# A change to a kernel

A Trainium2 kernel in raw Bass. Each change is traced through the code before it is run; then its result is given, and at the end why.

## The inputs

From the reference program:

~~~python
kernel_name = 'mk_xattn_ffn_d1_seqx_r8_160c64'
~~~

The reference program's inputs, by name, type and shape:

~~~text
x: float32 [4, 256, 256]
ctx_1024: float32 [4, 256, 128]
L0_xattn_Wq: float32 [128, 128]
L0_xattn_bq: float32 [128]
L0_xattn_Wk: float32 [128, 128]
L0_xattn_bk: float32 [128]
L0_ffn_gate_w: float32 [8, 256]
L0_ffn_w_gate: float32 [8, 128, 256]
L0_ffn_w_up: float32 [8, 128, 256]
L0_ffn_w_down: float32 [8, 256, 128]
L0_ffn_sh_gate: float32 [256, 256]
L0_ffn_sh_up: float32 [256, 256]
L0_ffn_sh_down: float32 [256, 256]
L0_ffn_se_gate_w: float32 [1, 256]
~~~

## The kernel

This version passes the check below. Parts that the changes do not touch are left out, as marked.

~~~python
from contextlib import ExitStack
import numpy as np
import concourse.bass as bass
from concourse import mybir
P = 128
B = 4
L = 256
D = 128
E = 8
LT = L // P
KT = L // P
HB = 2
HT = HB * LT
N = HB * L
UNITS = E + 2
R = E + 2
WU = 3 * KT * P
EPS = 1e-5
WARM = 8
SPLIT0 = 4
SLOTS = 4
ROWS = 32
RSQRT_SEED = float(0x5F1FFFF9)
RSQRT_STEPS = 9
RSQRT_A, RSQRT_B = 0.703952253, 2.38924456
# ... lines 26 to 29 left out
ALU = mybir.AluOpType
ACT = mybir.ActivationFunctionType
AX = mybir.AxisListType
def xattn_moe_kernel(nc, proj, x, router, ffn, out):
    with ExitStack() as ctx:
        def sb(name, shape, dt=F32):
            return ctx.enter_context(nc.sbuf_tensor(name, shape, dt))
        def sem(name):
            return ctx.enter_context(nc.semaphore(name))
        bank = [ctx.enter_context(nc.psum_tensor(f"bank{i}", [P, 512], F32)) for i in range(8)]
        gate_ps, comb_ps = bank[0], bank[2]
        acc_ps = bank[3:5]
# ... lines 42 to 46 left out
        ffn_hi = sb("ffn_hi", [P, UNITS, WU], F32R)
        ffn_lo = sb("ffn_lo", [P, UNITS, WU], F32R)
# ... lines 49 to 63 left out
        xcT = sb("xcT", [P, HB, KT, L])
        xcT_hi = sb("xcT_hi", [P, HB, KT, L], F32R)
        xcT_lo = sb("xcT_lo", [P, HB, KT, L], F32R)
# ... lines 67 to 70 left out
        probT_hi = sb("probT_hi", [P, HB, KT, L], F32R)
        probT_lo = sb("probT_lo", [P, HB, KT, L], F32R)
# ... lines 73 to 77 left out
        x1T = sb("x1T", [P, KT, B * L])
# ... lines 79 to 95 left out
        weighted = sb("weighted", [P, N])
        act_sb = sb("act_sb", [P, N])
        act_hi = sb("act_hi", [P, 2, N], F32R)
        act_lo = sb("act_lo", [P, 2, N], F32R)
# ... lines 100 to 108 left out
        warm_ready, mean_ready = sem("warm_ready"), sem("mean_ready")
        qk_ready, q_stored, k_stored = sem("qk_ready"), sem("q_stored"), sem("k_stored")
        xc_ready = [sem(f"xc_ready{b}") for b in range(B)]
        xcT_ready, xcT_hi_ready = sem("xcT_ready"), sem("xcT_hi_ready")
        energy_ready, nmax_ready, exp_ready = sem("energy_ready"), sem("nmax_ready"), sem("exp_ready")
        prob_ready, probT_ready, probT_hi_ready = sem("prob_ready"), sem("probT_ready"), sem("probT_hi_ready")
        xcT_stored = sem("xcT_stored")
        xcT_lo_ready, probT_lo_ready, nmean_ready = sem("xcT_lo_ready"), sem("probT_lo_ready"), sem("nmean_ready")
        xm_ready, x1_ready = sem("xm_ready"), sem("x1_ready")
        mean2_ready, x1c_ready, rsqrt_step = sem("mean2_ready"), sem("x1c_ready"), sem("rsqrt_step")
        xn_ready = [sem("xn_ready0"), sem("xn_ready1")]
        xnT_ready, xnT_hi_ready, xnT_lo_ready = sem("xnT_ready"), sem("xnT_hi_ready"), sem("xnT_lo_ready")
        x1T_ready, x1T_stored = sem("x1T_ready"), sem("x1T_stored")
        score_ready, margin_ready, tanh_ready = sem("score_ready"), sem("margin_ready"), sem("tanh_ready")
        comb_ready, combT_ready, combT_stored = sem("comb_ready"), sem("combT_ready"), sem("combT_stored")
        rows_stored = sem("rows_stored")
        comb_in = [sem(f"comb_in{e}") for e in range(E + 1)]
        cb_ready, gate_ready, up_ready, down_ready = (sem("cb_ready"), sem("gate_ready"), sem("up_ready"),
                                                      sem("down_ready"))
        sums_ready = sem("sums_ready")
        silu_ready, weighted_ready, act_ready = sem("silu_ready"), sem("weighted_ready"), sem("act_ready")
        act_hi_ready, act_lo_ready = sem("act_hi_ready"), sem("act_lo_ready")
        out_ready, out_stored = sem("out_ready"), sem("out_stored")
# ... lines 132 to 136 left out
        Q_BANK = [bank[3], bank[0], bank[3]]
        K_BANK = [bank[4], bank[2], bank[4]]
        UP_BANK = [bank[1], bank[7]] + [bank[2 - g % 2] for g in range(2, 2 * UNITS)]
        E_BANK = [bank[6], bank[1], bank[3], bank[4]]
        XCT_BANK = [bank[5], bank[0], bank[7], bank[5]]
        PT_BANK = [bank[7], bank[2], bank[4], bank[5]]
        XM_BANK = [bank[5], bank[0], bank[5], bank[6]]
        XNT_BANK = [bank[6], bank[1], bank[7], bank[5]]
        X1T_BANK = [bank[7], bank[2], bank[6], bank[7]]
        SCORE_BANK = [bank[5], bank[5]]
        COMBT_BANK = [bank[6], bank[6]]
        PIECES = [[(0, 0, N), (1, 0, N)], [(0, 0, N), (1, 0, L), (1, L, N)]]
        CTX = [(0, L), (L, N), (N, B * L)]
        def rsqrt_steps(norm, h, n):
            return (2 * h + norm - 1) * RSQRT_STEPS + n
        def tiles(ps):
            return ps[:, :].rearrange("p (t n) -> p t n", t=2)
        def scores_of(h):
            return SCORE_BANK[h][:, 0:HT * 2 * R].rearrange("p (t r) -> p t r", t=HT)
        def w_of(w, g, kind, k):
            c = (kind * KT + k) * P
            return w[:, g % UNITS, c:c + P]
        block = ctx.enter_context(nc.Block())
        @block.sync
        def _(sp):
            for i, (c0, c1) in enumerate(((0, C0 + L), (C0 + L, C0 + N), (C0 + N, C0 + B * L))):
                if i == 2:
                    sp.dma_start(router_sb[:], router).then_inc(router_in, 16)
                sp.dma_start(proj_sb[:, c0:c1], proj[:, c0:c1]).then_inc(proj_in[i], 16)
            for u in range(UNITS):
                if u >= SLOTS:
                    sp.wait_ge(ffn_split, u - SLOTS + 1)
                sp.dma_start(ffn_sb[:, u % SLOTS, :], ffn[u]).then_inc(ffn_in[u], 16)
                if u == SLOTS + 1:
                    sp.wait_ge(rows_stored, 1)
                    for e in range(1, E + 1):
                        sp.dma_start(comb_all[:, e, :], comb_rows[ROWS + e:ROWS + e + 1, 0:1, :]
                                     .broadcast_to([1, P, N])).then_inc(comb_in[e], 16)
            sp.wait_ge(rows_stored, 2)
            for e in range(E + 1):
                sp.wait_ge(weighted_ready, e + 1 if e < E else UNITS)
                sp.dma_start(comb_all[:, e, :], comb_rows[ROWS + e:ROWS + e + 1, 1:2, :]
                             .broadcast_to([1, P, N])).then_inc(comb_in[e], 16)
            done = 0
            for h in range(2):
                for k, c0, c1 in PIECES[h]:
                    done += 1
                    sp.wait_ge(out_ready, done)
                    sp.dma_start(out[k, :, h * N + c0:h * N + c1],
                                 x1T[:, k, h * N + c0:h * N + c1]).then_inc(out_stored, 16)
            sp.wait_ge(out_stored, 16 * done)
        @block.gpsimd
        def _(pool):
            def center(b):
                pool.wait_ge(mean_ready, b + 1)
                for i in range(b * LT, (b + 1) * LT):
                    last = pool.tensor_scalar(xc[:, i, :], x_sb[:, i, :], mv[:, i, 0:1], None, ALU.subtract)
                last.then_inc(xc_ready[b], 1)
            def store_xcT_lo(b):
                pool.wait_ge(xcT_stored, b + 1)
                pool.tensor_tensor(xcT_lo[:, b % HB], xcT[:, b % HB], xcT_hi[:, b % HB].bitcast(F32),
                                   ALU.subtract).then_inc(xcT_lo_ready, 1)
            def demean(b):
                pool.wait_ge(mean2_ready, b + 1)
                for i in range(b * LT, (b + 1) * LT):
                    last = pool.tensor_scalar(xn[:, i, :], x1[:, i, :], mv2[:, i, 0:1], None, ALU.subtract)
                last.then_inc(x1c_ready, 1)
            pool.memset(zeros[:], 0.0).then_inc(pool_step, 1)
            pool.wait_ge(pool_step, 1)
            pool.affine_select(out=ident[:], in_=zeros[:], compare_op=ALU.not_equal, fill=1.0, base=0,
                               pattern=[[-1, P]], channel_multiplier=1)
            pool.iota(iota8[:], pattern=[[0, HT], [1, E]], base=0, channel_multiplier=0,
                      allow_small_or_imprecise_dtypes=True).then_inc(const_ready, 1)
            pool.memset(select[:].bitcast(F32), 0.0)
            pool.memset(comb_parts[:].bitcast(F32), 0.0).then_inc(pool_step, 1)
            pool.wait_ge(pool_step, 2)
            for base in (0, -(E + 1)):
                pool.affine_select(out=select[:], in_=select[:], compare_op=ALU.not_equal, fill=1.0, base=base,
                                   pattern=[[0, P]], channel_multiplier=1).then_inc(pool_step, 1)
                pool.wait_ge(pool_step, 3 if base == 0 else 4)
            center(0)
            center(1)
            store_xcT_lo(0)
            pool.wait_ge(router_in, 16)
            pool.tensor_copy(router_parts[:, :, 0], router_sb[:]).then_inc(pool_step, 1)
            pool.wait_ge(pool_step, 5)
            pool.tensor_tensor(router_parts[:, :, 1], router_sb[:], router_parts[:, :, 0].bitcast(F32),
                               ALU.subtract).then_inc(router_split, 1)
            center(2)
            store_xcT_lo(1)
            demean(0)
            for u in range(UNITS):
                pool.wait_ge(ffn_hi_ready, u + 1)
                pool.tensor_tensor(ffn_lo[:, u, :], ffn_sb[:, u % SLOTS, :], ffn_hi[:, u, :].bitcast(F32),
                                   ALU.subtract).then_inc(ffn_split, 1)
                if u == 0:
                    store_xcT_lo(2)
                    store_xcT_lo(3)
                elif u == 6:
                    demean(2)
        @block.scalar
        def _(act):
# ... lines 239 to 241 left out
            def store(dst, bias, i, ps, stored, which):
                cols = slice(*CTX[i])
                act.wait_ge(qk_ready, 2 * i + which + 1)
                act.activation(dst[:, cols], ps[:, 0:CTX[i][1] - CTX[i][0]], ACT.Identity,
                               bias=bias).then_inc(stored, 1)
            def store_q(i):
                store(qT, bq, i, Q_BANK[i], q_stored, 0)
            def store_k(i):
                store(kT, bk, i, K_BANK[i], k_stored, 1)
            def split_hi(u):
                act.wait_ge(ffn_in[u], 16)
                act.copy(ffn_hi[:, u, :], ffn_sb[:, u % SLOTS, :]).then_inc(ffn_hi_ready, 1)
            def store_xcT(b):
                act.wait_ge(xcT_ready, b + 1)
                if b >= HB:
                    act.wait_ge(xm_ready, b - HB + 1)
                act.copy(xcT_hi[:, b % HB], tiles(XCT_BANK[b])).then_inc(xcT_hi_ready, 1)
            def store_plain_xcT(b):
                act.wait_ge(xcT_ready, b + 1)
                if b >= HB:
                    act.wait_ge(xcT_lo_ready, b - HB + 1)
                act.copy(xcT[:, b % HB], tiles(XCT_BANK[b])).then_inc(xcT_stored, 1)
            def load_table(func):
                act.activation(unread[:], unread_in[:], func)
            def exps(b):
                act.wait_ge(nmax_ready, b + 1)
                for t in range(LT):
                    i = b * LT + t
                    last = act.activation(pexp[:, b, t, :], tiles(E_BANK[b])[:, t, :], ACT.Exp,
                                          bias=nmax[:, i:i + 1], accum_out=psums[:, i:i + 1])
                last.then_inc(exp_ready, 1)
            def store_probT(b):
                act.wait_ge(probT_ready, b + 1)
                act.copy(probT_hi[:, b % HB], tiles(PT_BANK[b])).then_inc(probT_hi_ready, 1)
            def center(b):
                act.wait_ge(nmean_ready, 1)
                for t in range(LT):
                    last = act.activation(xc[:, b * LT + t, :], x_sb[:, b * LT + t, :], ACT.Identity,
                                          bias=nmean[:, t:t + 1])
                last.then_inc(xc_ready[b], 1)
            def scale_xn(b):
                act.wait_ge(x1c_ready, b // HB + 1)
                act.wait_ge(rsqrt_step, rsqrt_steps(2, b // HB, RSQRT_STEPS))
                for i in range(b * LT, (b + 1) * LT):
                    last = act.activation(xn[:, i, :], xn[:, i, :], ACT.Copy, scale=rstd2[:, i:i + 1])
                last.then_inc(xn_ready[0], 1)
            def store_xnT_hi(b):
                act.wait_ge(xnT_ready, b + 1)
                act.copy(xnT_hi[:, :, b * L:(b + 1) * L], tiles(XNT_BANK[b])).then_inc(xnT_hi_ready, 1)
            def store_x1T(b):
                act.wait_ge(x1T_ready, b + 1)
                act.copy(x1T[:, :, b * L:(b + 1) * L], tiles(X1T_BANK[b])).then_inc(x1T_stored, 1)
            def routing_tanh(h):
                act.wait_ge(margin_ready, h + 1)
                act.activation(tanh_sb[:], margin[:], ACT.Tanh, scale=0.5).then_inc(tanh_ready, 1)
            def store_combT(h):
                act.wait_ge(combT_ready, h + 1)
                act.copy(combT[:], COMBT_BANK[h][:, :]).then_inc(combT_stored, 1)
            def store_rows(h):
                act.wait_ge(combT_ready, h + 1)
                rows = slice(ROWS, ROWS + E + 1)
                act.copy(comb_rows[rows, h, :], COMBT_BANK[h][rows, :]).then_inc(rows_stored, 1)
            act.wait_ge(warm_ready, 1)
            load_table(ACT.Exp)
# ... lines 306 to 308 left out
            store_xcT(0)
            store_plain_xcT(0)
            exps(0)
            exps(1)
            store_probT(0)
            store_xcT(1)
            store_probT(1)
            store_plain_xcT(1)
            store_q(2)
            store_k(2)
            split_hi(0)
            center(3)
            split_hi(1)
            for b in (2, 3):
                store_xcT(b)
                store_plain_xcT(b)
            scale_xn(0)
            for b in range(HB):
                store_xnT_hi(b)
            for b in range(HB, B):
                exps(b)
            split_hi(2)
            load_table(ACT.Silu)
            between = {0: [(store_x1T, 0), (store_x1T, 1), (routing_tanh, 0), (store_probT, 2), (store_probT, 3),
                           (store_combT, 0), (store_rows, 0),
                           (split_hi, 3)],
                       4: [(scale_xn, 2)],
                       5: [(store_xnT_hi, 2), (store_xnT_hi, 3), (store_x1T, 2)],
                       6: [(store_x1T, 3), (routing_tanh, 1)], 8: [(store_rows, 1)]}
            for g in range(2 * UNITS):
                act.wait_ge(gate_ready, g + 1)
                if g >= 2:
                    act.wait_ge(weighted_ready, g - 1)
                act.activation(silu_sb[:, g % 2, :], gate_ps[:, :], ACT.Silu).then_inc(silu_ready, 1)
                if g == 0:
                    for step, i in between[0]:
                        step(i)
                act.wait_ge(act_ready, g + 1)
                if g >= 2:
                    act.wait_ge(down_ready, g - 1)
                act.copy(act_hi[:, g % 2, :], act_sb[:]).then_inc(act_hi_ready, 1)
                if g:
                    for step, i in between.get(g, []):
                        step(i)
                if SPLIT0 + g < UNITS:
                    split_hi(SPLIT0 + g)
        @block.vector
        def _(dve):
            count = [0]
            def then(ins):
                count[0] += 1
                ins.then_inc(dve_step, 1)
                dve.wait_ge(dve_step, count[0])
            def rsqrt(norm, h, first=0, last=RSQRT_STEPS):
                n0, n1 = h * HT, (h + 1) * HT
                var = (mv, mv2)[norm - 1][:, n0:n1, 1]
                y = (rstd, rstd2)[norm - 1][:, n0:n1]
                v, s, t = veps[:, n0:n1], seed[:, n0:n1], yy[:, n0:n1]
                for n in range(first, last):
                    if n == 0:
                        dve.wait_ge((mean_ready, mean2_ready)[norm - 1], (h + 1) * HB)
                    else:
                        dve.wait_ge(rsqrt_step, rsqrt_steps(norm, h, n))
                    a, c = ((-RSQRT_A, RSQRT_A * RSQRT_B), (-0.5, 1.5))[n // 3 == 2]
                    if n == 0:
                        step = dve.tensor_scalar(v, var, EPS, None, ALU.add)
                    elif n == 1:
                        step = dve.tensor_scalar(s, v.bitcast(I32), 1, None, ALU.logical_shift_right)
                    elif n == 2:
                        step = dve.tensor_scalar(y.bitcast(I32), s, -1.0, RSQRT_SEED, ALU.mult, ALU.add)
                    elif n % 3 == 0:
                        step = dve.scalar_tensor_tensor(t, y, a, y, ALU.mult, ALU.mult)
                    elif n % 3 == 1:
                        step = dve.tensor_tensor(t, t, v, ALU.mult)
                    else:
                        step = dve.scalar_tensor_tensor(y, t, c, y, ALU.add, ALU.mult)
                    step.then_inc(rsqrt_step, 1)
            def moments(src, st, m, b):
                for i in range(b * LT, (b + 1) * LT):
                    last = dve.bn_stats(st[:, i, :], src[:, i, :])
                then(last)
                for i in range(b * LT, (b + 1) * LT):
                    last = dve.bn_aggr(m[:, i, :], st[:, i, :])
                return last
            def norm1_moments(b):
                dve.wait_ge(x_in[b], 16)
                moments(x_sb, stats, mv, b).then_inc(mean_ready, 1)
            def norm1_nmean(b):
                dve.wait_ge(mean_ready, b + 1)
                dve.tensor_scalar(nmean[:], mv[:, b * LT:(b + 1) * LT, 0], -1.0, None,
                                  ALU.mult).then_inc(nmean_ready, 1)
            def row_max(b):
                dve.wait_ge(energy_ready, b + 1)
                dve.reduce_max(nmax[:, b * LT:(b + 1) * LT], tiles(E_BANK[b]), AX.X,
                               negate=True).then_inc(nmax_ready, 1)
            def normalise(b):
                dve.wait_ge(exp_ready, b + 1)
                then(dve.reciprocal(rsum[:, b * LT:(b + 1) * LT], psums[:, b * LT:(b + 1) * LT]))
                for t in range(LT):
                    i = b * LT + t
                    last = dve.tensor_scalar(pexp[:, b, t, :], pexp[:, b, t, :], rsum[:, i:i + 1], None, ALU.mult)
                last.then_inc(prob_ready, 1)
            def store_probT_lo(b):
                dve.wait_ge(probT_hi_ready, b + 1)
                dve.tensor_tensor(probT_lo[:, b % HB], tiles(PT_BANK[b]), probT_hi[:, b % HB].bitcast(F32),
                                  ALU.subtract).then_inc(probT_lo_ready, 1)
            def add_attention(b):
                dve.wait_ge(rsqrt_step, rsqrt_steps(1, b // HB, RSQRT_STEPS))
                dve.wait_ge(xm_ready, b + 1)
                for t in range(LT):
                    i = b * LT + t
                    last = dve.scalar_tensor_tensor(x1[:, i, :], tiles(XM_BANK[b])[:, t, :], rstd[:, i:i + 1],
                                                    x_sb[:, i, :], ALU.mult, ALU.add)
                last.then_inc(x1_ready, 1)
            def norm2_moments(b):
                dve.wait_ge(x1_ready, b + 1)
                moments(x1, stats2, mv2, b).then_inc(mean2_ready, 1)
            def norm2(b):
                dve.wait_ge(rsqrt_step, rsqrt_steps(2, b // HB, RSQRT_STEPS))
                for i in range(b * LT, (b + 1) * LT):
                    last = dve.tensor_scalar(xn[:, i, :], x1[:, i, :], mv2[:, i, 0:1], rstd2[:, i:i + 1],
                                             ALU.subtract, ALU.mult)
                last.then_inc(xn_ready[1], 1)
            def store_xnT_lo(b):
                dve.wait_ge(xnT_hi_ready, b + 1)
                cols = slice(b * L, (b + 1) * L)
                dve.tensor_tensor(xnT_lo[:, :, cols], tiles(XNT_BANK[b]), xnT_hi[:, :, cols].bitcast(F32),
                                  ALU.subtract).then_inc(xnT_lo_ready, 1)
            def top_two(h):
                dve.wait_ge(score_ready, h + 1)
                then(dve.tensor_reduce(score[:], scores_of(h).rearrange("p t (i r) -> p t r i", i=2), AX.X, ALU.add))
                for t in range(HT):
                    dve.max(top[:, t, :], score[:, t, 0:E])
                then(dve.tensor_copy(margin[:, :, 1], score[:, :, E]))
                dve.tensor_tensor(margin[:, :, 0], top[:, :, 0], top[:, :, 1],
                                  ALU.subtract).then_inc(margin_ready, 1)
                for t in range(HT):
                    last = dve.max_index(topi[:, t, :], top[:, t, :], score[:, t, 0:E])
                then(last)
            def combine(h):
                comb = comb_parts[:, :, ROWS:ROWS + E + 1].bitcast(F32)
                for i, pick in enumerate((pick0, pick1)):
                    last = dve.tensor_tensor(pick[:], iota8[:], topi[:, :, i:i + 1].broadcast_to([P, HT, E]),
                                             ALU.is_equal)
                then(last)
                then(dve.tensor_tensor(differ[:], pick0[:], pick1[:], ALU.subtract))
                dve.wait_ge(tanh_ready, h + 1)
                then(dve.tensor_scalar(share[:], tanh_sb[:, :, 0], 0.5, 0.5, ALU.mult, ALU.add))
                dve.tensor_scalar(comb[:, :, E], tanh_sb[:, :, 1], 0.5, 0.5, ALU.mult, ALU.add)
                then(dve.tensor_tensor(differ[:], differ[:], share[:].rearrange("p (t i) -> p t i", i=1)
                                       .broadcast_to([P, HT, E]), ALU.mult))
                last = dve.tensor_tensor(comb[:, :, 0:E], differ[:], pick1[:], ALU.add)
                if h == 0:
                    then(last)
                    then(dve.tensor_copy(comb_parts[:, :, 0:E + 1], comb))
                    last = dve.tensor_tensor(comb_parts[:, :, E + 1:2 * (E + 1)], comb,
                                             comb_parts[:, :, 0:E + 1].bitcast(F32), ALU.subtract)
                last.then_inc(comb_ready, 1)
            def finish(h, pieces):
                dve.wait_ge(x1T_stored, (h + 1) * HB)
                for k, c0, c1 in pieces:
                    if k == 0:
                        dve.wait_ge(sums_ready, h + 1)
                    else:
                        dve.wait_ge(down_ready, (h + 1) * UNITS)
                    rows = x1T[:, k, h * N + c0:h * N + c1]
                    dve.tensor_tensor(rows, acc_ps[k][:, c0:c1], rows, ALU.add).then_inc(out_ready, 1)
            dve.memset(unread_in[:], 0.0)
            dve.memset(warm[:], 0.0).then_inc(warm_ready, 1)
            for b in range(B):
                norm1_moments(b)
            norm1_nmean(3)
            row_max(0)
            rsqrt(1, 0, 0, 2)
            row_max(1)
            rsqrt(1, 0, 2, 3)
            normalise(0)
            rsqrt(1, 0, 3, 4)
            normalise(1)
            rsqrt(1, 0, 4, 7)
            store_probT_lo(0)
            rsqrt(1, 0, 7)
            store_probT_lo(1)
            for b in range(HB):
                add_attention(b)
                norm2_moments(b)
            rsqrt(2, 0)
            norm2(1)
            row_max(2)
# ... lines 498 to 501 left out
                normalise(b)
            dve.wait_ge(const_ready, 1)
            top_two(0)
            combine(0)
            store_probT_lo(2)
            store_probT_lo(3)
            after_act = {1: [(add_attention, 2)], 2: [(norm2_moments, 2)], 3: [(rsqrt, 2, 1, 0, 3)],
                         4: [(norm2, 3)], 7: [(combine, 1)]}
            after_lo = {0: [(rsqrt, 1, 1)], 1: [(add_attention, 3)], 2: [(norm2_moments, 3)],
                        3: [(rsqrt, 2, 1, 3)],
                        5: [(store_xnT_lo, 2), (store_xnT_lo, 3)], 6: [(top_two, 1)]}
            for g in range(2 * UNITS):
                dve.wait_ge(silu_ready, g + 1)
                if g == 0:
                    dve.wait_ge(cb_ready, 1)
                    weights = comb_ps[:, :]
                else:
                    e = min(g % UNITS, E)
                    dve.wait_ge(comb_in[e], 16 * (1 + (g >= UNITS and e > 0)))
                    weights = comb_all[:, e, :]
                dve.tensor_tensor(weighted[:], weights, silu_sb[:, g % 2, :], ALU.mult).then_inc(weighted_ready, 1)
                dve.wait_ge(weighted_ready, g + 1)
                dve.wait_ge(up_ready, g + 1)
                dve.tensor_tensor(act_sb[:], UP_BANK[g][:, :], weighted[:], ALU.mult).then_inc(act_ready, 1)
                for step, *args in after_act.get(g, []):
                    step(*args)
                dve.wait_ge(act_hi_ready, g + 1)
                dve.tensor_tensor(act_lo[:, g % 2, :], act_sb[:], act_hi[:, g % 2, :].bitcast(F32),
                                  ALU.subtract).then_inc(act_lo_ready, 1)
                for step, *args in after_lo.get(g, []):
                    step(*args)
                if g == UNITS:
                    finish(0, PIECES[0])
            finish(1, PIECES[1])
        @block.tensor
        def _(pe):
            def project(i):
                c0, c1 = CTX[i]
                pe.wait_ge(proj_in[i], 16)
                for w, ps, stored in ((wqT, Q_BANK[i], q_stored), (wkT, K_BANK[i], k_stored)):
                    if i == HB:
                        pe.wait_ge(stored, 1)
                    pe.matmul(ps[:, 0:c1 - c0], w, ctxT[:, c0:c1], start=True, stop=True).then_inc(qk_ready, 1)
            def transpose4(dst, src):
                for k in range(KT):
                    for t in range(LT):
                        last = pe.transpose(dst[:, k, t * P:(t + 1) * P], src[:, t, k * P:(k + 1) * P], ident[:])
                return last
            def energy(b):
                pe.wait_ge(q_stored, min(b, HB) + 1)
                pe.wait_ge(k_stored, min(b, HB) + 1)
                for t in range(LT):
                    n = b * L + t * P
                    last = pe.matmul(tiles(E_BANK[b])[:, t, :], qT[:, n:n + P], kT[:, b * L:(b + 1) * L],
                                     start=True, stop=True)
                last.then_inc(energy_ready, 1)
            def transpose_xc(b):
                pe.wait_ge(xc_ready[b], 1)
                transpose4(tiles(XCT_BANK[b]), xc[:, b * LT:(b + 1) * LT, :]).then_inc(xcT_ready, 1)
            def transpose_prob(b):
                pe.wait_ge(prob_ready, b + 1)
                transpose4(tiles(PT_BANK[b]), pexp[:, b]).then_inc(probT_ready, 1)
            def attend(b):
                for x_part, p_part, ready in ((xcT_hi, probT_hi, (xcT_hi_ready, probT_hi_ready)),
                                              (xcT_lo, probT_hi, (xcT_lo_ready,)),
                                              (xcT_hi, probT_lo, (probT_lo_ready,))):
                    for part in ready:
                        pe.wait_ge(part, b + 1)
                    for t in range(LT):
                        for k in range(KT):
                            last = pe.matmul(tiles(XM_BANK[b])[:, t, :], x_part[:, b % HB, k, t * P:(t + 1) * P],
                                             p_part[:, b % HB, k, :], start=(x_part is xcT_hi and p_part is
                                                                             probT_hi and t == 0 and k == 0),
                                             stop=(p_part is probT_lo and t == LT - 1 and k == KT - 1))
                last.then_inc(xm_ready, 1)
            def warm_up(n):
                for _ in range(n):
                    pe.matmul(comb_ps[:, :], warm[:, 0:P], warm[:], start=True, stop=True)
            def transpose_xn(b):
                pe.wait_ge(xn_ready[b % HB], b // HB + 1)
                transpose4(tiles(XNT_BANK[b]), xn[:, b * LT:(b + 1) * LT, :]).then_inc(xnT_ready, 1)
            def transpose_x1(b):
                transpose4(tiles(X1T_BANK[b]), x1[:, b * LT:(b + 1) * LT, :]).then_inc(x1T_ready, 1)
            def route(h):
                pe.wait_ge(router_split, 1)
                pe.wait_ge(xcT_stored, 4)
                pe.wait_ge(xnT_lo_ready, (h + 1) * HB)
                for t in range(HT):
                    cols = slice(h * N + t * P, h * N + (t + 1) * P)
                    parts = [(a, k) for k in range(KT) for a in (xnT_lo, xnT_hi)]
                    for i, (a, k) in enumerate(parts):
                        last = pe.matmul(scores_of(h)[:, t, :], a[:, k, cols],
                                         router_parts[:, k].rearrange("p i r -> p (i r)"),
                                         start=(i == 0), stop=(i == len(parts) - 1))
                last.then_inc(score_ready, 1)
            def transpose_comb(h):
                pe.wait_ge(comb_ready, h + 1)
                for t in range(HT):
                    last = pe.transpose(COMBT_BANK[h][:, t * P:(t + 1) * P], comb_parts[:, t, :].bitcast(F32),
                                        ident[:])
                last.then_inc(combT_ready, 1)
            def weights_of_tokens():
                pe.wait_ge(combT_stored, 1)
                pe.wait_ge(x1T_stored, 2)
                pe.matmul(comb_ps[:, :], select[:], combT[:], start=True, stop=True).then_inc(cb_ready, 1)
            def hidden(g, kind, ps):
                cols = slice(g // UNITS * N, (g // UNITS + 1) * N)
                pe.wait_ge(xnT_hi_ready, (g // UNITS + 1) * HB)
                parts = [(w, a, k) for w, a in ((ffn_hi, xnT_hi), (ffn_lo, xnT_hi), (ffn_hi, xnT_lo))
                         for k in range(KT)]
                for i, (w, a, k) in enumerate(parts):
                    if i == 4:
                        pe.wait_ge(xnT_lo_ready, (g // UNITS + 1) * HB)
                    last = pe.matmul(ps[:, :], w_of(w, g, kind, k), a[:, k, cols],
                                     start=(i == 0), stop=(i == len(parts) - 1))
                return last
            def down(g):
                if g == 0:
                    pe.wait_ge(exp_ready, 3)
                    pe.wait_ge(probT_lo_ready, 3)
                if g == UNITS:
                    pe.wait_ge(out_ready, len(PIECES[0]))
                for parts, ready in ((((ffn_hi, act_hi), (ffn_lo, act_hi)), act_hi_ready),
                                     (((ffn_hi, act_lo),), act_lo_ready)):
                    pe.wait_ge(ready, g + 1)
                    for k in range(KT):
                        for w, a in parts:
                            last = pe.matmul(acc_ps[k][:, :], w_of(w, g, 2, k), a[:, g % 2, :],
                                             start=(g % UNITS == 0 and w is ffn_hi and a is act_hi),
                                             stop=(g % UNITS == UNITS - 1 and a is act_lo))
                        if k == 0 and g % UNITS == UNITS - 1 and parts[0][1] is act_lo:
                            last.then_inc(sums_ready, 1)
                last.then_inc(down_ready, 1)
            def before_second(step, b):
                if (step, b) == (transpose_prob, 2):
                    pe.wait_ge(exp_ready, 4)
                elif (step, b) == (transpose_prob, 3):
                    pe.wait_ge(margin_ready, 1)
                elif (step, b) == (transpose_xc, 2):
                    pe.wait_ge(probT_lo_ready, 1)
                elif (step, b) == (transpose_xc, 3):
                    pe.wait_ge(x1_ready, 1)
                elif (step, b) == (attend, 2):
                    pe.wait_ge(probT_lo_ready, 4)
                elif (step, b) == (attend, 3):
                    pe.wait_ge(rows_stored, 1)
                elif (step, b) == (transpose_xn, 2):
                    pe.wait_ge(act_ready, 2)
                elif (step, b) == (transpose_xn, 3):
                    pe.wait_ge(x1_ready, 3)
                elif (step, b) == (transpose_x1, 2):
                    pe.wait_ge(x1_ready, 4)
                elif (step, b) == (transpose_x1, 3):
                    pe.wait_ge(xnT_lo_ready, 3)
                elif (step, b) == (transpose_comb, 1):
                    pe.wait_ge(x1T_stored, 3)
# ... lines 658 to 663 left out
            energy(0)
            energy(1)
            project(2)
            transpose_prob(0)
            transpose_xc(1)
            transpose_prob(1)
            pe.wait_ge(xcT_stored, 1)
            attend(0)
            pe.wait_ge(xcT_stored, 2)
            attend(1)
            for b in (2, 3):
                before_second(transpose_xc, b)
                transpose_xc(b)
            energy(2)
            energy(3)
            warm_up(WARM)
            transpose_xn(0)
            transpose_xn(1)
            pe.wait_ge(xcT_stored, 3)
            transpose_x1(0)
            transpose_x1(1)
            between = {1: [(attend, 2), (attend, 3)],
                       5: [(transpose_xn, 2), (transpose_xn, 3), (transpose_x1, 2)],
                       6: [(transpose_x1, 3), (route, 1)], 8: [(transpose_comb, 1)]}
            for g in range(2 * UNITS):
                if g < UNITS:
                    pe.wait_ge(ffn_split, g + 1)
                if g >= 1:
                    pe.wait_ge(silu_ready, g)
                if g == 1:
                    before_second(transpose_prob, 2)
                    transpose_prob(2)
                    before_second(transpose_prob, 3)
                    transpose_prob(3)
                hidden(g, 0, gate_ps).then_inc(gate_ready, 1)
                if g == 0:
                    route(0)
                if g == 1:
                    transpose_comb(0)
                    pe.wait_ge(x1T_stored, 1)
                elif g == 2:
                    pe.wait_ge(act_ready, 1)
                    pe.wait_ge(weighted_ready, 1)
                elif g >= 3:
                    pe.wait_ge(act_ready, g - 1)
                hidden(g, 1, UP_BANK[g]).then_inc(up_ready, 1)
                if g == 1:
                    weights_of_tokens()
# ... lines 712 to 717 left out
def kernel(x, ctx_1024, L0_xattn_Wq, L0_xattn_bq, L0_xattn_Wk, L0_xattn_bk, L0_ffn_gate_w, L0_ffn_w_gate,
# ... lines 719 to 721 left out
    def rows(a):
        return np.asarray(a, dtype=np.float32)
# ... lines 724 to 728 left out
    def hidden_blocks(experts, shared):
        w = np.concatenate([rows(experts), rows(shared).reshape(2, P, L)], axis=0)
        return w.reshape(UNITS, P, KT, P).transpose(0, 3, 2, 1).reshape(UNITS, P, KT * P)
# ... lines 732 to 737 left out
    args = [nc.dram_tensor(name, a.shape, F32, kind="ExternalInput").ap() for name, a in arrays.items()]
    out = nc.dram_tensor("out", (KT, P, B * L), F32, kind="ExternalOutput").ap()
# ... lines 740 to 743 left out
~~~

## The check

Each version is built for the chip and then run in the instruction-level simulator with its race detector on. The run must end, and the outputs must be finite and agree with the reference within bounds. A version can fail by a data race, a semaphore race, a deadlock, NaN or inf, wrong values, a read of memory that it has not written, or a refusal by the build. The simulator fills memory that was never written with NaN and refuses most reads of bytes that still belong to an earlier tile.

## Change 1, to the kernel above

~~~diff
--- before.py
+++ after.py
@@ -112,8 +112,9 @@
         xcT_ready, xcT_hi_ready = sem("xcT_ready"), sem("xcT_hi_ready")
         energy_ready, nmax_ready, exp_ready = sem("energy_ready"), sem("nmax_ready"), sem("exp_ready")
         prob_ready, probT_ready, probT_hi_ready = sem("prob_ready"), sem("probT_ready"), sem("probT_hi_ready")
-        xcT_stored = sem("xcT_stored")
-        xcT_lo_ready, probT_lo_ready, nmean_ready = sem("xcT_lo_ready"), sem("probT_lo_ready"), sem("nmean_ready")
+        xcT_stored = {b: sem(f"xcT_stored{b}") for b in (0, 2, 3)}
+        xcT_lo_ready = [sem(f"xcT_lo_ready{b}") for b in range(B)]
+        probT_lo_ready, nmean_ready = sem("probT_lo_ready"), sem("nmean_ready")
         xm_ready, x1_ready = sem("xm_ready"), sem("x1_ready")
         mean2_ready, x1c_ready, rsqrt_step = sem("mean2_ready"), sem("x1c_ready"), sem("rsqrt_step")
         xn_ready = [sem("xn_ready0"), sem("xn_ready1")]
@@ -145,6 +146,8 @@
         X1T_BANK = [bank[7], bank[2], bank[6], bank[7]]
         SCORE_BANK = [bank[5], bank[5]]
         COMBT_BANK = [bank[6], bank[6]]
+        def columns(g):
+            return [slice(0, N)] if g < 2 * UNITS - 1 else [slice(0, L), slice(L, N)]
         PIECES = [[(0, 0, N), (1, 0, N)], [(0, 0, N), (1, 0, L), (1, L, N)]]
         CTX = [(0, L), (L, N), (N, B * L)]
         def rsqrt_steps(norm, h, n):
@@ -156,6 +159,12 @@
         def w_of(w, g, kind, k):
             c = (kind * KT + k) * P
             return w[:, g % UNITS, c:c + P]
+        def store_out(engine, h, pieces):
+            for i in pieces:
+                k, c0, c1 = PIECES[h][i]
+                engine.wait_ge(out_ready, h * len(PIECES[0]) + i + 1)
+                engine.dma_start(out[k, :, h * N + c0:h * N + c1],
+                                 x1T[:, k, h * N + c0:h * N + c1]).then_inc(out_stored, 16)
         block = ctx.enter_context(nc.Block())
         @block.sync
         def _(sp):
@@ -177,14 +186,9 @@
                 sp.wait_ge(weighted_ready, e + 1 if e < E else UNITS)
                 sp.dma_start(comb_all[:, e, :], comb_rows[ROWS + e:ROWS + e + 1, 1:2, :]
                              .broadcast_to([1, P, N])).then_inc(comb_in[e], 16)
-            done = 0
             for h in range(2):
-                for k, c0, c1 in PIECES[h]:
-                    done += 1
-                    sp.wait_ge(out_ready, done)
-                    sp.dma_start(out[k, :, h * N + c0:h * N + c1],
-                                 x1T[:, k, h * N + c0:h * N + c1]).then_inc(out_stored, 16)
-            sp.wait_ge(out_stored, 16 * done)
+                store_out(sp, h, range(0, len(PIECES[h]), 1 + h))
+            sp.wait_ge(out_stored, 16 * (len(PIECES[0]) + len(PIECES[1])))
         @block.gpsimd
         def _(pool):
             def center(b):
@@ -193,9 +197,9 @@
                     last = pool.tensor_scalar(xc[:, i, :], x_sb[:, i, :], mv[:, i, 0:1], None, ALU.subtract)
                 last.then_inc(xc_ready[b], 1)
             def store_xcT_lo(b):
-                pool.wait_ge(xcT_stored, b + 1)
+                pool.wait_ge(xcT_stored[b], 1)
                 pool.tensor_tensor(xcT_lo[:, b % HB], xcT[:, b % HB], xcT_hi[:, b % HB].bitcast(F32),
-                                   ALU.subtract).then_inc(xcT_lo_ready, 1)
+                                   ALU.subtract).then_inc(xcT_lo_ready[b], 1)
             def demean(b):
                 pool.wait_ge(mean2_ready, b + 1)
                 for i in range(b * LT, (b + 1) * LT):
@@ -223,7 +227,6 @@
             pool.tensor_tensor(router_parts[:, :, 1], router_sb[:], router_parts[:, :, 0].bitcast(F32),
                                ALU.subtract).then_inc(router_split, 1)
             center(2)
-            store_xcT_lo(1)
             demean(0)
             for u in range(UNITS):
                 pool.wait_ge(ffn_hi_ready, u + 1)
@@ -259,8 +262,8 @@
             def store_plain_xcT(b):
                 act.wait_ge(xcT_ready, b + 1)
                 if b >= HB:
-                    act.wait_ge(xcT_lo_ready, b - HB + 1)
-                act.copy(xcT[:, b % HB], tiles(XCT_BANK[b])).then_inc(xcT_stored, 1)
+                    act.wait_ge(xcT_lo_ready[b - HB], 1)
+                act.copy(xcT[:, b % HB], tiles(XCT_BANK[b])).then_inc(xcT_stored[b], 1)
             def load_table(func):
                 act.activation(unread[:], unread_in[:], func)
             def exps(b):
@@ -313,7 +316,6 @@
             store_probT(0)
             store_xcT(1)
             store_probT(1)
-            store_plain_xcT(1)
             store_q(2)
             store_k(2)
             split_hi(0)
@@ -327,11 +329,10 @@
                 store_xnT_hi(b)
             for b in range(HB, B):
                 exps(b)
-            split_hi(2)
             load_table(ACT.Silu)
-            between = {0: [(store_x1T, 0), (store_x1T, 1), (routing_tanh, 0), (store_probT, 2), (store_probT, 3),
+            between = {0: [(routing_tanh, 0), (store_x1T, 0), (store_x1T, 1), (store_probT, 2), (store_probT, 3),
                            (store_combT, 0), (store_rows, 0),
-                           (split_hi, 3)],
+                           (split_hi, 2), (split_hi, 3)],
                        4: [(scale_xn, 2)],
                        5: [(store_xnT_hi, 2), (store_xnT_hi, 3), (store_x1T, 2)],
                        6: [(store_x1T, 3), (routing_tanh, 1)], 8: [(store_rows, 1)]}
@@ -343,15 +344,17 @@
                 if g == 0:
                     for step, i in between[0]:
                         step(i)
-                act.wait_ge(act_ready, g + 1)
                 if g >= 2:
                     act.wait_ge(down_ready, g - 1)
-                act.copy(act_hi[:, g % 2, :], act_sb[:]).then_inc(act_hi_ready, 1)
+                for i, cols in enumerate(columns(g)):
+                    act.wait_ge(act_ready, g + 1 + i)
+                    act.copy(act_hi[:, g % 2, cols], act_sb[:, cols]).then_inc(act_hi_ready, 1)
                 if g:
                     for step, i in between.get(g, []):
                         step(i)
                 if SPLIT0 + g < UNITS:
                     split_hi(SPLIT0 + g)
+            store_out(act, 1, range(1, len(PIECES[1]), 2))
         @block.vector
         def _(dve):
             count = [0]
@@ -408,6 +411,10 @@
                     i = b * LT + t
                     last = dve.tensor_scalar(pexp[:, b, t, :], pexp[:, b, t, :], rsum[:, i:i + 1], None, ALU.mult)
                 last.then_inc(prob_ready, 1)
+            def store_xcT_lo(b):
+                dve.wait_ge(xcT_hi_ready, b + 1)
+                dve.tensor_tensor(xcT_lo[:, b % HB], tiles(XCT_BANK[b]), xcT_hi[:, b % HB].bitcast(F32),
+                                  ALU.subtract).then_inc(xcT_lo_ready[b], 1)
             def store_probT_lo(b):
                 dve.wait_ge(probT_hi_ready, b + 1)
                 dve.tensor_tensor(probT_lo[:, b % HB], tiles(PT_BANK[b]), probT_hi[:, b % HB].bitcast(F32),
@@ -487,7 +494,9 @@
             normalise(1)
             rsqrt(1, 0, 4, 7)
             store_probT_lo(0)
-            rsqrt(1, 0, 7)
+            rsqrt(1, 0, 7, 8)
+            store_xcT_lo(1)
+            rsqrt(1, 0, 8)
             store_probT_lo(1)
             for b in range(HB):
                 add_attention(b)
@@ -505,9 +514,10 @@
             combine(0)
             store_probT_lo(2)
             store_probT_lo(3)
-            after_act = {1: [(add_attention, 2)], 2: [(norm2_moments, 2)], 3: [(rsqrt, 2, 1, 0, 3)],
+            rsqrt(1, 1, 0, 3)
+            after_act = {0: [(rsqrt, 1, 1, 3, 6)], 1: [(add_attention, 2)], 2: [(norm2_moments, 2)], 3: [(rsqrt, 2, 1, 0, 3)],
                          4: [(norm2, 3)], 7: [(combine, 1)]}
-            after_lo = {0: [(rsqrt, 1, 1)], 1: [(add_attention, 3)], 2: [(norm2_moments, 3)],
+            after_lo = {0: [(rsqrt, 1, 1, 6)], 1: [(add_attention, 3)], 2: [(norm2_moments, 3)],
                         3: [(rsqrt, 2, 1, 3)],
                         5: [(store_xnT_lo, 2), (store_xnT_lo, 3)], 6: [(top_two, 1)]}
             for g in range(2 * UNITS):
@@ -522,12 +532,15 @@
                 dve.tensor_tensor(weighted[:], weights, silu_sb[:, g % 2, :], ALU.mult).then_inc(weighted_ready, 1)
                 dve.wait_ge(weighted_ready, g + 1)
                 dve.wait_ge(up_ready, g + 1)
-                dve.tensor_tensor(act_sb[:], UP_BANK[g][:, :], weighted[:], ALU.mult).then_inc(act_ready, 1)
+                for cols in columns(g):
+                    dve.tensor_tensor(act_sb[:, cols], UP_BANK[g][:, cols], weighted[:, cols],
+                                      ALU.mult).then_inc(act_ready, 1)
                 for step, *args in after_act.get(g, []):
                     step(*args)
-                dve.wait_ge(act_hi_ready, g + 1)
-                dve.tensor_tensor(act_lo[:, g % 2, :], act_sb[:], act_hi[:, g % 2, :].bitcast(F32),
-                                  ALU.subtract).then_inc(act_lo_ready, 1)
+                for i, cols in enumerate(columns(g)):
+                    dve.wait_ge(act_hi_ready, g + 1 + i)
+                    dve.tensor_tensor(act_lo[:, g % 2, cols], act_sb[:, cols], act_hi[:, g % 2, cols].bitcast(F32),
+                                      ALU.subtract).then_inc(act_lo_ready, 1)
                 for step, *args in after_lo.get(g, []):
                     step(*args)
                 if g == UNITS:
@@ -562,11 +575,13 @@
                 pe.wait_ge(prob_ready, b + 1)
                 transpose4(tiles(PT_BANK[b]), pexp[:, b]).then_inc(probT_ready, 1)
             def attend(b):
-                for x_part, p_part, ready in ((xcT_hi, probT_hi, (xcT_hi_ready, probT_hi_ready)),
-                                              (xcT_lo, probT_hi, (xcT_lo_ready,)),
-                                              (xcT_hi, probT_lo, (probT_lo_ready,))):
-                    for part in ready:
-                        pe.wait_ge(part, b + 1)
+                pe.wait_ge(xcT_hi_ready, b + 1)
+                pe.wait_ge(probT_hi_ready, b + 1)
+                for x_part, p_part in ((xcT_hi, probT_hi), (xcT_lo, probT_hi), (xcT_hi, probT_lo)):
+                    if x_part is xcT_lo:
+                        pe.wait_ge(xcT_lo_ready[b], 1)
+                    elif p_part is probT_lo:
+                        pe.wait_ge(probT_lo_ready, b + 1)
                     for t in range(LT):
                         for k in range(KT):
                             last = pe.matmul(tiles(XM_BANK[b])[:, t, :], x_part[:, b % HB, k, t * P:(t + 1) * P],
@@ -584,7 +599,7 @@
                 transpose4(tiles(X1T_BANK[b]), x1[:, b * LT:(b + 1) * LT, :]).then_inc(x1T_ready, 1)
             def route(h):
                 pe.wait_ge(router_split, 1)
-                pe.wait_ge(xcT_stored, 4)
+                pe.wait_ge(xcT_stored[3], 1)
                 pe.wait_ge(xnT_lo_ready, (h + 1) * HB)
                 for t in range(HT):
                     cols = slice(h * N + t * P, h * N + (t + 1) * P)
@@ -621,16 +636,19 @@
                     pe.wait_ge(probT_lo_ready, 3)
                 if g == UNITS:
                     pe.wait_ge(out_ready, len(PIECES[0]))
-                for parts, ready in ((((ffn_hi, act_hi), (ffn_lo, act_hi)), act_hi_ready),
-                                     (((ffn_hi, act_lo),), act_lo_ready)):
-                    pe.wait_ge(ready, g + 1)
+                for c, cols in enumerate(columns(g)):
+                    pe.wait_ge(act_hi_ready, g + 1 + c)
                     for k in range(KT):
-                        for w, a in parts:
-                            last = pe.matmul(acc_ps[k][:, :], w_of(w, g, 2, k), a[:, g % 2, :],
-                                             start=(g % UNITS == 0 and w is ffn_hi and a is act_hi),
-                                             stop=(g % UNITS == UNITS - 1 and a is act_lo))
-                        if k == 0 and g % UNITS == UNITS - 1 and parts[0][1] is act_lo:
-                            last.then_inc(sums_ready, 1)
+                        for w in (ffn_hi, ffn_lo):
+                            pe.matmul(acc_ps[k][:, cols], w_of(w, g, 2, k), act_hi[:, g % 2, cols],
+                                      start=(g % UNITS == 0 and w is ffn_hi), stop=False)
+                for k in range(KT):
+                    for c, cols in enumerate(columns(g)):
+                        pe.wait_ge(act_lo_ready, g + 1 + c)
+                        last = pe.matmul(acc_ps[k][:, cols], w_of(ffn_hi, g, 2, k), act_lo[:, g % 2, cols],
+                                         start=False, stop=(g % UNITS == UNITS - 1 and cols.stop == N))
+                    if k == 0 and g % UNITS == UNITS - 1:
+                        last.then_inc(sums_ready, 1)
                 last.then_inc(down_ready, 1)
             def before_second(step, b):
                 if (step, b) == (transpose_prob, 2):
@@ -667,9 +685,9 @@
             transpose_prob(0)
             transpose_xc(1)
             transpose_prob(1)
-            pe.wait_ge(xcT_stored, 1)
+            pe.wait_ge(xcT_stored[0], 1)
             attend(0)
-            pe.wait_ge(xcT_stored, 2)
+            pe.wait_ge(xcT_lo_ready[1], 1)
             attend(1)
             for b in (2, 3):
                 before_second(transpose_xc, b)
@@ -679,7 +697,7 @@
             warm_up(WARM)
             transpose_xn(0)
             transpose_xn(1)
-            pe.wait_ge(xcT_stored, 3)
+            pe.wait_ge(xcT_stored[2], 1)
             transpose_x1(0)
             transpose_x1(1)
             between = {1: [(attend, 2), (attend, 3)],
@@ -688,13 +706,13 @@
             for g in range(2 * UNITS):
                 if g < UNITS:
                     pe.wait_ge(ffn_split, g + 1)
-                if g >= 1:
-                    pe.wait_ge(silu_ready, g)
                 if g == 1:
                     before_second(transpose_prob, 2)
                     transpose_prob(2)
                     before_second(transpose_prob, 3)
                     transpose_prob(3)
+                if g >= 1:
+                    pe.wait_ge(silu_ready, g)
                 hidden(g, 0, gate_ps).then_inc(gate_ready, 1)
                 if g == 0:
                     route(0)
~~~

### Trace

1. Hunks in order.
- `xcT_stored` becomes a dict with keys 0, 2, 3; `xcT_lo_ready` becomes one semaphore per batch.
- `columns(g)`: one slice 0:512, two slices of 256 only at g = 19.
- `store_out(engine, h, pieces)`: output DMAs from `x1T`; SP takes h=0 pieces 0, 1 and h=1 pieces 0, 2.
- Pool: per-batch semaphores; `store_xcT_lo(1)` removed.
- ACT: `store_plain_xcT(1)` removed; `split_hi(2)` moved into `between[0]`; `routing_tanh(0)` moved ahead of `store_x1T`; `act_hi` copy per column slice; ACT issues h=1 piece 1.
- DVE: new `store_xcT_lo(1)` reads `XCT_BANK[1]` = bank0; `rsqrt(1,0)` and `rsqrt(1,1)` split; `act_sb`, `act_lo` per slice.
- PE: waits in `attend`, `route`, `down` rewritten; `silu_ready` wait moved below the g=1 transposes.

2. Semaphore keys. `xcT_stored[b]` is used for b = 0, 2, 3 in pool and ACT, and as [0], [2], [3] on PE. Key 1 never appears. `store_plain_xcT(2)` waits `xcT_lo_ready[0]` (pool), `store_plain_xcT(3)` waits `xcT_lo_ready[1]` (DVE). Each semaphore gets exactly one increment. Five semaphores are added.

3. New DVE read of bank0. The operands are one PSUM input, one SBUF input and an F32R SBUF output; the Trainium skill, "PSUM — Partial Sum Buffer", allows VectorE one PSUM tensor input. The writer is `transpose_xc(1)`. DVE waits `xcT_hi_ready >= 2`, raised by ACT's `store_xcT(1)`, which waited `xcT_ready >= 2`; so the transposes and ACT's read of bank0 are both finished. The earlier ACT reader of bank0, `store_q(1)`, lies in the left-out ACT lines before `store_xcT(0)`; `energy(1)` waits `q_stored >= 2` before the transposes overwrite it. The next writer of bank0 is `attend(1)` (`XM_BANK[1]`), behind `pe.wait_ge(xcT_lo_ready[1], 1)`. The bank is guarded on both sides.

4. Reuse of slot 1. `xcT_hi[:,1]` is rewritten by `store_xcT(3)` after `xm_ready >= 2`; `attend(1)` followed DVE's read of it. `xcT_lo[:,1]` is rewritten by pool's `store_xcT_lo(3)` after `xcT_stored[3]`, which follows `store_xcT(3)` in ACT's FIFO, so `attend(1)` has read it. `xcT[:,1]` is first written at b = 3 and read only by pool at b = 3: no unwritten read.

5. Can `store_xcT_lo(1)` block DVE forever? ACT order: `exps(0)`, `exps(1)`, `store_probT(0)`, `store_xcT(1)`. These need `nmax_ready` 2, `prob_ready` 1 and `xc_ready[1]`, all produced before DVE reaches the new call. Later, `store_probT_lo(1)` needs ACT's `store_probT(1)`, which needs only `transpose_prob(1)`. No cycle.

6. What did the removed waits carry? The old `xcT_stored >= 2` came after `store_probT(1)` on ACT; `attend(1)` waits `probT_hi_ready >= 2` itself. Pool's removed call waited only `xcT_stored`. `demean(0)` has its own `mean2_ready >= 1`. Pool's `store_xcT_lo(2)` reads `xcT_hi[:,0]`, copied by ACT just before the copy that raises `xcT_stored[2]`, in a strict FIFO.

7. `rsqrt_step` counts. `rsqrt_steps(1,0,n)` = n, (2,0) = 9+n, (1,1) = 18+n, (2,1) = 27+n. DVE order: (1,0) steps 0-6, 7, 8; (2,0) 0-8 gives 18; (1,1) 0-2, then 3-5 at g=0 `after_act`, 6-8 at g=0 `after_lo`, giving 27. `add_attention(2)` at g=1 waits 27. Columns 4:8 of `veps`, `seed`, `yy` are next written at g=3. The count agrees.

8. Moving `split_hi(2)`. ACT order stays 0, 1, 2, 3, then `split_hi(4)` at the end of g=0, so `ffn_hi_ready` counts in order. Does anything before it in `between[0]` need `ffn_split >= 3`? `store_probT(2/3)` and `store_combT(0)` need PE at g=1, which waits `ffn_split >= 2` (`split_hi(1)`, earlier). `hidden(1,0)` needs `silu_ready >= 1`, issued before `between[0]`. `transpose_comb(0)` needs DVE's `combine(0)`, which needs `tanh_ready` 1. PE needs `ffn_split >= 3` only at g=2, and ACT reaches `split_hi(2)` without PE's g=2. The SP wait `rows_stored >= 1` at u=5 comes after `ffn_split >= 2`. Closed.

9. `routing_tanh(0)` first. It waits `margin_ready` 1, from `top_two(0)`, from `route(0)` on PE at g=0. `route(0)` waits `router_split`, `xcT_stored[3]`, `xnT_lo_ready >= 2`, none of which needs `store_x1T`. No deadlock.

10. Does the reorder plus the moved `silu_ready` wait expose a bank? `X1T_BANK[0]` = bank7, `X1T_BANK[1]` = bank2, read by ACT in `store_x1T`. PE writers: `transpose_prob(2)` bank4 (after `exp_ready >= 4`; `row_max(3)` precedes `exps(3)`), `transpose_prob(3)` bank5 (after `margin_ready` 1, so the score read is done; `store_plain_xcT(2)` read bank7, `(3)` read bank5, covered by `route`). `transpose_comb(0)` writes bank6, read earlier as `XNT_BANK[0]` by ACT and DVE, covered by `xnT_lo_ready >= 2`. `hidden(1,1)` writes bank7 after `x1T_stored >= 1`; `weights_of_tokens` writes bank2 after `x1T_stored >= 2`. `hidden(1,0)` into bank0 still follows `silu_ready >= 1`. Previously `tanh_ready` implied the x1T stores; the explicit waits cover both banks without it. `tanh_sb` and `margin` keep their waits.

11. g = 19 by hand. `act_ready` reaches 20 then 21; ACT waits 20, 21 and raises `act_hi_ready` to 20, 21; DVE waits those and raises `act_lo_ready` 20, 21; PE waits g+1+c = 20, 21. `UP_BANK[19]` = bank1 is read twice by DVE alone. The `act_sb` write follows g=18's `act_hi_ready >= 19` wait on DVE. `act_hi[:,1]` waits `down_ready >= 18`. For g < 19 the loops reduce to one slice with the old counts.

12. Accumulation in `down`. `start` is set only for g%10 = 0 and `w is ffn_hi`, once per bank (3, 4), full width. At g=19 no matmul has `start`, so half-width writes add onto set bits. `stop` appears only on the final 256:512 matmul of each bank; the Trainium skill, "PSUM — Partial Sum Buffer", states that `last_mm` has no observable effect. `sums_ready` rides the last k=0 matmul, after every bank3 write, since matmuls complete in program order; bank4 is read after `down_ready >= 20`. When `last` carries `sums_ready` at k=0, `down_ready` goes on the k=1 matmul, a different instruction. The lines calling `down` are left out.

13. Output. `out_ready` waits: SP 1, 2, 3, 5; ACT 4. These match `finish` order (0,0:N), (1,0:L), (1,L:N). The regions are disjoint. Five DMAs give 80; only the full 80 is awaited, so no partial count is trusted. ACT is a legal DMA issuer.

14. Weighing. No wait is unsatisfiable, every moved read has an ordered writer, and the counts agree. The riskiest new access is DVE's read of bank0 in `store_xcT_lo(1)`, closed by `dve.wait_ge(xcT_hi_ready, b + 1)` before it and `pe.wait_ge(xcT_lo_ready[1], 1)` ahead of `attend(1)`. The version is expected to pass.

Verdict before the run: it passes the check (chance of passing: 77 in 100).

### Result

The version passed the check.

## Why change 1 passed

A near version failed with a data race:

~~~text
PsumBankConflict: PSUM bank conflict (core 0): DVE READ(bank3) and the earlier PE WRITE(bank3) both use PSUM bank 3, partitions 0-31, and nothing orders them: the earlier instruction is PE instruction #548 and engine DVE is only synchronized with PE instructions through #546.
Prior Instruction I-1631 :  PE Matmult wait:S[act_lo_ready]>=21 out=[dt.float32@bank3_set+256:[[512, 128], [1, 256]]] in=[dt.float32r@act_lo_set+768:[[1024, 128], [1, 256]], dt.float32r@ffn_hi_set+7424:[[7680, 128], [1, 128]]] start_tensor_calc=False stop_tensor_calc=True tile_size=(128, 128) tile_position=(0, 0)  update:S[sums_ready]++1
[cut]
~~~

From that version to this one:

~~~diff
--- before.py
+++ after.py
@@ -149,6 +149,5 @@
         def columns(g):
             return [slice(0, N)] if g < 2 * UNITS - 1 else [slice(0, L), slice(L, N)]
-        PIECES = [[(k, cols.start, cols.stop) for cols in columns((h + 1) * UNITS - 1) for k in range(KT)]
-                  for h in range(2)]
+        PIECES = [[(0, 0, N), (1, 0, N)], [(0, 0, N), (1, 0, L), (1, L, N)]]
         CTX = [(0, L), (L, N), (N, B * L)]
         def rsqrt_steps(norm, h, n):
@@ -475,9 +474,9 @@
             def finish(h, pieces):
                 dve.wait_ge(x1T_stored, (h + 1) * HB)
-                for i, (k, c0, c1) in enumerate(pieces):
-                    if h == 0 and k == 1:
-                        dve.wait_ge(down_ready, UNITS)
+                for k, c0, c1 in pieces:
+                    if k == 0:
+                        dve.wait_ge(sums_ready, h + 1)
                     else:
-                        dve.wait_ge(sums_ready, i + 1 + h)
+                        dve.wait_ge(down_ready, (h + 1) * UNITS)
                     rows = x1T[:, k, h * N + c0:h * N + c1]
                     dve.tensor_tensor(rows, acc_ps[k][:, c0:c1], rows, ALU.add).then_inc(out_ready, 1)
@@ -638,18 +637,18 @@
                 if g == UNITS:
                     pe.wait_ge(out_ready, len(PIECES[0]))
-                for parts, ready in ((((ffn_hi, act_hi), (ffn_lo, act_hi)), act_hi_ready),
-                                     (((ffn_hi, act_lo),), act_lo_ready)):
+                for c, cols in enumerate(columns(g)):
+                    pe.wait_ge(act_hi_ready, g + 1 + c)
+                    for k in range(KT):
+                        for w in (ffn_hi, ffn_lo):
+                            pe.matmul(acc_ps[k][:, cols], w_of(w, g, 2, k), act_hi[:, g % 2, cols],
+                                      start=(g % UNITS == 0 and w is ffn_hi), stop=False)
+                for k in range(KT):
                     for c, cols in enumerate(columns(g)):
-                        pe.wait_ge(ready, g + 1 + c)
-                        for k in range(KT):
-                            for w, a in parts:
-                                last = pe.matmul(acc_ps[k][:, cols], w_of(w, g, 2, k), a[:, g % 2, cols],
-                                                 start=(g % UNITS == 0 and w is ffn_hi and a is act_hi),
-                                                 stop=(g % UNITS == UNITS - 1 and a is act_lo and
-                                                       cols.stop == N))
-                            if a is act_lo and (g == 2 * UNITS - 1 or (g == UNITS - 1 and k == 0)):
-                                last.then_inc(sums_ready, 1)
-                if g < 2 * UNITS - 1:
-                    last.then_inc(down_ready, 1)
+                        pe.wait_ge(act_lo_ready, g + 1 + c)
+                        last = pe.matmul(acc_ps[k][:, cols], w_of(ffn_hi, g, 2, k), act_lo[:, g % 2, cols],
+                                         start=False, stop=(g % UNITS == UNITS - 1 and cols.stop == N))
+                    if k == 0 and g % UNITS == UNITS - 1:
+                        last.then_inc(sums_ready, 1)
+                last.then_inc(down_ready, 1)
             def before_second(step, b):
                 if (step, b) == (transpose_prob, 2):
~~~

The tightest place is g = 19, where `columns(g)` splits each accumulator bank into two half-width writes. The Trainium skill, "PSUM — Partial Sum Buffer", states that two engines collide on one bank and quadrant even at disjoint columns, and that matmuls complete in program order.

The near version raised `sums_ready` after every `act_lo` matmul at g = 19, in the order bank3 0:256, bank4 0:256, bank3 256:512, bank4 256:512. Its `PIECES[1]` began with (0, 0, 256), and `dve.wait_ge(sums_ready, i + 1 + h)` asked for 2: one increment from g = 9, one from the first of those matmuls. I-1631 is the third: it waits `act_lo_ready>=21` and writes `bank3_set+256`. It is #548, while DVE is synchronized through #546, two earlier, likely that first matmul.

The same write stands in the passing version. There `for k in range(KT)` is the outer loop of the `act_lo` pass, and `if k == 0 and g % UNITS == UNITS - 1: last.then_inc(sums_ready, 1)` follows both column halves. So `dve.wait_ge(sums_ready, h + 1)` passes only after the last bank3 write. Both bank4 pieces wait `down_ready >= 20`, carried by the last matmul. A chip run of either version: not run.

The trace in hindsight. Step 12 decided it: `sums_ready` "after every bank3 write". Step 14 ranked the bank0 read riskiest; the near version failed at bank3.

Step 5, "all produced before DVE reaches the new call", is false for `xc_ready[1]`: Pool's `center(1)` raises it after `mean_ready >= 2`, and no earlier printed DVE wait orders it. No cycle follows.

Step 12, `stop` "only on the final 256:512 matmul", holds at g = 19; g = 9 also sets `stop`, on the 0:512 `act_lo` matmuls.

Step 3 guessed that `store_q(1)` sits in left-out lines. Steps 8 and 12 rested on the unprinted calls to `down`. The pass settles both for the simulator.

To carry over. When matmuls into one PSUM bank are split by columns, check that the increment releasing another engine's read covers the last matmul into that whole bank, for example by sitting on that matmul, on a later matmul, or on another engine's instruction that waited for one of these, since disjoint columns of one bank and quadrant still collide.
